# A change to a kernel

A Trainium2 kernel in raw Bass. Each change is traced through the code before it is run; then its result is given, and at the end why.

## The inputs

From the reference program:

~~~python
kernel_name = 'mk_prb_d1_jaxref_r4_14a4fa'
~~~

The reference program's inputs, by name, type and shape:

~~~text
L0_attn_x: float32 [1, 4096, 256]
L0_attn_in_proj_w: float32 [1024, 256]
L0_attn_conv_w: float32 [512, 1, 4]
L0_attn_conv_b: float32 [512]
L0_attn_x_proj_w: float32 [544, 512]
L0_attn_dt_proj_w: float32 [512, 512]
L0_attn_dt_proj_b: float32 [512]
L0_attn_A_log: float32 [512, 16]
L0_attn_D: float32 [512]
L0_attn_out_proj_w: float32 [256, 512]
L0_ffn_gate_w: float32 [256, 8]
L0_ffn_w1: float32 [8, 256, 1024]
L0_ffn_w2: float32 [8, 1024, 256]
~~~

## The kernel

This version passes the check below. Parts that the changes do not touch are left out, as marked.

~~~python
from contextlib import ExitStack
import numpy as np
import concourse.bass as bass
from concourse import mybir
ALU = mybir.AluOpType
ACT = mybir.ActivationFunctionType
F32 = mybir.dt.float32
F32R = mybir.dt.float32r
I32 = mybir.dt.int32
AX_X = mybir.AxisListType.X
P = 128
L = 4096
D = 256
KD = D // P
DI = 512
CT = DI // P
S = 16
TAPS = 4
T = 256
NCH = L // T
TT = T // P
NT = L // P
SQ = 4
NQ = S // SQ
STEPS = CT * NQ
E = 8
F = 1024
FT = F // P
HF = F // 2
SLOTS = 72
GROUPS = NCH // 2
GS = 2 * STEPS
GM = SLOTS // (GROUPS - 2)
BLOCK_AT = [m * GS // GM for m in range(GM - 1)] + [GS - 4]
FOLD_FROM = GS - 4
AHEAD = 2
EPS = 1e-5
SP_CUT = 30.0
PJ_X, PJ_OUT, PJ_Z, PJ_DT, PJ_BC, PJ_SPREAD = 8, 10, 11, 13, 15, 16
PJ_HEAD = 15
def pj_index(J, r):
    if isinstance(J, int) and J == 0 and r < PJ_OUT:
        return PJ_HEAD + r
    if isinstance(J, int) and J >= NCH - 1 and r == PJ_OUT:
        return PJ_HEAD - 1 + 24 * (NCH - 1) + PJ_X + J - (NCH - 1)
    return PJ_HEAD - 1 + 24 * J + r
def pj_ahead(J, r):
    if isinstance(J, int) and J == 0:
        return {PJ_X: 0, PJ_X + 1: 1, PJ_Z: 2, PJ_Z + 1: 3, PJ_DT: 4, PJ_DT + 1: 5, PJ_BC: 6}.get(r, r - PJ_SPREAD + 7)
    return pj_index(J - 1, r)
def spread_use(J, q, i):
    if q < 2:
        return pj_ahead(J, PJ_SPREAD + 4 * q + i)
    return pj_index(J, 4 * (q - 2) + i)
def wait(eng, sem, value):
    if isinstance(value, int) and value <= 0:
        return
    eng.wait_ge(sem, value)
def mamba_moe_kernel(nc, x, in_wT, conv_w, conv_b, xp_w, bc_wT, dt_wT, dt_b, A_log, D_skip, out_wT,
                     gate_w, w1, w2, out):
    with ExitStack() as ctx:
        def sb(name, shape, dt=F32):
            return ctx.enter_context(nc.sbuf_tensor(name, shape, dt))
        def sem(name):
            return ctx.enter_context(nc.semaphore(name))
        xnT_d = nc.dram_tensor("xnT_d", [NCH, P, KD * T], F32, kind="Internal").ap()
        rows_d = nc.dram_tensor("rows_d", [(SLOTS + 8) * P, D], F32, kind="Internal").ap()
        yrows_d = nc.dram_tensor("yrows_d", [SLOTS * P, D], F32, kind="Internal").ap()
        mix_d = nc.dram_tensor("mix_d", [L, D], F32, kind="Internal").ap()
        w2s = sb("w2s", [P, E * FT * D])
        w1s = sb("w1s", [P, 3, KD, HF])
        w_in = sb("w_in", [P, KD, 2 * DI])
        w_dt = sb("w_dt", [P, CT, DI])
        w_bc = sb("w_bc", [P, CT, P])
        w_out = sb("w_out", [P, CT, D])
        ident = sb("ident", [P, P])
        pick = sb("pick", [P, 2 * S], F32R)
        a_neg = sb("a_neg", [P, CT, S])
# ... lines 79 to 81 left out
        dskip = sb("dskip", [P, CT])
        gw = sb("gw", [P, KD, E])
        bc = sb("bc", [P, 2, S, T])
        xnT = sb("xnT", [P, KD, T])
        xres = sb("xres", [P, TT, D])
        xraw = sb("xraw", [P, CT, TAPS - 1 + T])
# ... lines 88 to 95 left out
        bcr = sb("bcr", [P, T], F32R)
        xs = sb("xs", [P, 3, D])
        xsT = sb("xsT", [P, KD, P])
        hT = sb("hT", [P, FT, P])
        pos = sb("pos", [P, 2, NT], I32)
        wgt = sb("wgt", [P, 2, NT])
        slot_e = sb("slot_e", [P, SLOTS + AHEAD], I32)
        xc = dx
        xnT_all = w2s[:, 0:L * KD].rearrange("p (j k t) -> p j k t", k=KD, t=T)
        xn_all = w2s[:, L * KD:].rearrange("p (n d) -> p n d", d=D)
        xw_tmp = delta.rearrange("p a c t -> p (a c t)").rearrange("p (c j) -> p c j", c=CT)
        dtw_tmp = dx.rearrange("p a c t -> p (a c t)").rearrange("p (c j) -> p c j", c=CT)
        w1s_flat = w1s.rearrange("p r k f -> p (r k f)")
        hT_flat = hT.rearrange("p f n -> p (f n)")
        zeros = w1s_flat[:, 0:8 * D]
        stats = w1s_flat[:, 8 * D:8 * D + 6 * NT].rearrange("p (n k) -> p n k", k=6)
# ... lines 112 to 124 left out
        hs = ctx.enter_context(nc.psum_tensor("hs", [P, 2, SQ * T], F32))
        ysum = ctx.enter_context(nc.psum_tensor("ysum", [P, 512], F32))
        pj = ctx.enter_context(nc.psum_tensor("pj", [P, 512], F32))
        m0 = ctx.enter_context(nc.psum_tensor("m0", [P, 512], F32))
        m1 = ctx.enter_context(nc.psum_tensor("m1", [P, 512], F32))
        def hs_bank(J):
            return hs[:, J // 2 % 2, 512 * (J % 2):512 * (J % 2) + 512]
# ... lines 132 to 154 left out
        ys_out = [sem(f"ys_out{i}") for i in range(3)]
        xsT_full, xsT_ready, h_full, h_act, y_full, y_ready = (
            sem("xsT_full"), sem("xsT_ready"), sem("h_full"), sem("h_act"), sem("y_full"), sem("y_ready"))
        pick_in = [sem(f"pick_in{i}") for i in range(4)]
        mix_in = [sem(f"mix_in{i}") for i in range(4)]
        fin_half, fin_ready = sem("fin_half"), sem("fin_ready")
        fin_out = [sem(f"fin_out{i}") for i in range(4)]
        x_t = x.rearrange("(n p) d -> p n d", p=P)
        mix_t = mix_d.rearrange("(n p) d -> p n d", p=P)
        out_t = out.rearrange("(n p) d -> p n d", p=P)
        rows_t = rows_d.rearrange("(n p) d -> n p d", p=P)
        yrows_t = yrows_d.rearrange("(n p) d -> n p d", p=P)
        N_W = 12
        N_CONST = 6
        block = ctx.enter_context(nc.Block())
        @block.sync
        def _(sp):
            for i in range(8):
                nc.sync.dma_start(xn_all[:, 4 * i:4 * i + 4, :], x_t[:, 4 * i:4 * i + 4, :]).then_inc(x_load[i], 16)
            sp.wait_ge(w_load, 16 * N_W)
            for J in range(NCH):
                sp.wait_ge(head_Tcopy, J + 1)
                nc.sync.dma_start(xnT_d[J], xnT_all[:, J].rearrange("p k t -> p (k t)")).then_inc(head_Tstore, 16)
            sp.wait_ge(zero_ready, 1)
            zview = rows_d.rearrange("(b p r) d -> b p (r d)", p=P, r=8)
            for b in range(SLOTS // 8 + 1):
                nc.sync.dma_start(zview[b], zeros).then_inc(zero_stored, 16)
            sp.wait_ge(head_Tstore, 16 * NCH)
            def load_xnT(J):
                nc.sync.dma_start(xnT[:].rearrange("p k t -> p (k t)"),
                                  xnT_d[bass.ds(J, 1), :, :].rearrange("o p n -> (o p) n")).then_inc(xnT_in, 16)
            def expert_of(slot):
                return sp.value_load(slot_e[0:1, bass.ds(slot, 1)], min_val=0, max_val=E - 1)
            def load_w1(e, hf, ring):
                nc.sync.dma_start(w1s[:, ring].rearrange("p k f -> p (k f)"),
                                  w1[bass.ds(2 * e + hf, 1), :, :].rearrange("o p n -> (o p) n")).then_inc(w1_in[ring], 16)
            def load_rows(slot, ring):
                nc.sync.dma_start(xs[:, ring, :], rows_t[bass.ds(slot, 1), :, :].rearrange("o p d -> (o p) d")
                                  ).then_inc(xs_in[ring], 16)
            def load_w2(e):
                nc.sync.dma_start(w2s[:, e * FT * D:(e + 1) * FT * D], w2[e]).then_inc(w2_load, 16)
            def load_mix(n):
                b = n % 4
                sp.wait_ge(mix_out, 16 * (n // TT + 1))
                if n == 0:
                    for r in range(3):
                        sp.wait_ge(w1_in[r], 16 * (2 * SLOTS // 3 + 1))
                    sp.wait_ge(h_full, 2 * SLOTS + 2)
                wait(sp, fin_out[b], 16 * (n // 4))
                nc.sync.dma_start(fin[:, 3 * b, :], mix_t[:, n, :]).then_inc(mix_in[b], 16)
            def store_out(n):
                sp.wait_ge(fin_ready, n + 1)
                nc.sync.dma_start(out_t[:, n, :], fin[:, 3 * (n % 4), :]).then_inc(fin_out[n % 4], 16)
            load_xnT(1)
            sp.wait_ge(gate_done, NT)
            for e in range(E // 2):
                load_w2(e)
            def body(g, first=False, last=False):
                blocks = not (first or last)
                for kk in range(GS):
                    ci, k = kk // STEPS, kk % STEPS
                    J = 2 * g + ci
                    if k == 8 and not last:
                        sp.wait_ge(pj_full, pj_index(J, PJ_Z + 1) + 1)
                        load_xnT(J + 2)
                    if k == 7:
                        if not (first and ci == 0):
                            sp.wait_ge(pj_free, pj_index(J, PJ_OUT) + 1)
                            nc.sync.dma_start(mix_t[:, bass.ds(TT * (J - 1), TT), :], xres[:]).then_inc(mix_out, 16)
                    if k == 10:
                        wait(sp, mix_out, 16 * J)
                        nc.sync.dma_start(xres[:], x_t[:, bass.ds(TT * J, TT), :]).then_inc(xres_in, 16)
                    if blocks:
                        for m in range(GM):
                            block_io(g, kk, m)
                    if last:
                        if kk >= 4:
                            store_out(kk - 4)
                        if kk < NT - TT:
                            load_mix(kk)
            def block_io(g, kk, m):
                slot = GM * (g - 1) + m
                if kk == BLOCK_AT[m] + 1:
                    e, e_next = expert_of(slot + 1), expert_of(slot + 2)
                    sp.wait_ge(h_full, 2 * slot + 3)
                    load_w1(e, 1, (2 * m + 3) % 3)
                    sp.wait_ge(h_full, 2 * slot + 4)
                    load_w1(e_next, 0, (2 * m + 4) % 3)
                    sp.wait_ge(ys_out[(m + 2) % 3], 16 * (4 * (g - 1) + (m + 2) // 3 + 1))
                    load_rows(slot + 2, (m + 2) % 3)
                if kk == BLOCK_AT[m] + 3:
                    sp.wait_ge(y_ready, slot + 2)
                    nc.sync.dma_start(yrows_t[bass.ds(slot, 1), :, :].rearrange("o p d -> (o p) d"),
                                      xs[:, m % 3, :]).then_inc(ys_out[m % 3], 16)
            body(0, first=True)
            sp.wait_ge(route_ready, 1)
            e = expert_of(0)
            load_w1(e, 0, 0)
            load_w1(e, 1, 1)
            load_w1(expert_of(1), 0, 2)
            sp.wait_ge(scattered, 16 * 2 * NT)
            load_rows(0, 0)
            load_rows(1, 1)
            for r in range(3):
                sp.sem_inc(ys_out[r], 16)
            for e in range(E // 2, E):
                load_w2(e)
            with sp.Fori(1, GROUPS - 1) as g:
                body(g)
            body(GROUPS - 1, last=True)
            sp.wait_ge(pj_free, pj_index(NCH, PJ_OUT) + 1)
            nc.sync.dma_start(mix_t[:, TT * (NCH - 1):TT * NCH, :], xres[:]).then_inc(mix_out, 16)
            for n in range(NT - TT, NT):
                load_mix(n)
            for n in range(NT - 4, NT):
                store_out(n)
            for b in range(4):
                sp.wait_ge(fin_out[b], 16 * NT // 4)
            for r in range(AHEAD):
                sp.wait_ge(xs_in[r], 16 * (SLOTS // 3 + 1))
        @block.gpsimd
        def _(pool):
            nc.gpsimd.memset(zeros, 0.0).then_inc(zero_ready, 1)
            nc.gpsimd.memset(ident[:], 0.0)
            nc.gpsimd.memset(half[:, 0, 0:2 * P], 0.0)
            nc.gpsimd.memset(pickf, 0.0).then_inc(const_ready, 1)
            pool.wait_ge(const_ready, 1)
            nc.gpsimd.affine_select(out=ident[:], in_=ident[:], compare_op=ALU.not_equal, fill=1.0, base=0,
                                    pattern=[[-1, P]], channel_multiplier=1)
            nc.gpsimd.affine_select(out=upper, in_=upper, compare_op=ALU.is_ge, fill=1.0, base=0,
                                    pattern=[[-1, P]], channel_multiplier=1)
            nc.gpsimd.memset(ones, 1.0).then_inc(const_ready, 1)
            nc.gpsimd.affine_select(out=pickf, in_=pickf, compare_op=ALU.not_equal, fill=1.0, base=0,
                                    pattern=[[-1, 2 * S]], channel_multiplier=1).then_inc(const_ready, 1)
            pool.wait_ge(const_ready, 3)
            nc.gpsimd.affine_select(out=pickf, in_=pickf, compare_op=ALU.not_equal, fill=1.0, base=-2 * S,
                                    pattern=[[-1, 2 * S]], channel_multiplier=1).then_inc(const_ready, 1)
            nc.gpsimd.iota(em8i, pattern=[[1, E]], base=-E, channel_multiplier=0).then_inc(const_ready, 1)
            nc.gpsimd.iota(sloti, pattern=[[1, SLOTS]], base=0, channel_multiplier=0).then_inc(const_ready, 1)
            def scatter(n, c):
                nc.gpsimd.indirect_dma_start(
                    out=rows_d, out_offset=bass.IndirectOffsetOnAxis(ap=pos[:, c, n:n + 1], axis=0),
                    in_=xn_all[:, n, :], in_offset=None).then_inc(scattered, 16)
            def gather(n):
                b = n % 4
                wait(pool, fin_ready, n - 3)
                for c in range(2):
                    nc.gpsimd.indirect_dma_start(
                        out=fin[:, 3 * b + 1 + c, :], out_offset=None, in_=yrows_d,
                        in_offset=bass.IndirectOffsetOnAxis(ap=pos[:, c, n:n + 1], axis=0)).then_inc(pick_in[b], 16)
            def make_u(g, kk):
                ci, k = kk // STEPS, kk % STEPS
                J, c, q = 2 * g + ci, k // NQ, k % NQ
                K = GS * g + kk
                if k == 0:
                    pool.wait_ge(dx_ready, J + 1)
                if c == 0:
                    pool.wait_ge(pj_free, spread_use(J, q, 1) + 1)
                wait(pool, scan_done, K - 1)
                nc.gpsimd.tensor_tensor(
                    u[:, kk % 2, :].rearrange("p (s t) -> p s t", s=SQ),
                    dx[:, ci, c, :].unsqueeze(1).broadcast_to([P, SQ, T]),
                    bc[:, 0, SQ * q:SQ * q + SQ, :], ALU.mult).then_inc(u_done, 1)
            def halve(g, kk):
                K = GS * g + kk
                pool.wait_ge(mul_done, K + 1)
                if not (isinstance(K, int) and K < GS):
                    pool.wait_ge(sum_done, K - 3)
                nc.gpsimd.tensor_tensor(half[:, kk % 4, :], prod[:, kk % 2, 0:SQ * T // 2],
                                        prod[:, kk % 2, SQ * T // 2:SQ * T], ALU.add).then_inc(half_done, 1)
            def gate(g, ci, c):
                J = 2 * g + ci
                pool.wait_ge(y_skip, CT * J + c + 1)
                nc.gpsimd.tensor_tensor(gz[:, ci % 2, c, :], xin[:, ci % 2, c, :], gz[:, ci % 2, c, :],
                                        ALU.mult).then_inc(gated, 1)
            def body(g, first=False, last=False):
                for kk in range(GS):
                    if not (last and kk == GS - 1):
                        make_u(g if kk < GS - 1 else g + 1, (kk + 1) % GS)
                    if kk == 0 and not first:
                        halve(g - 1, GS - 1)
                    if kk > 0 and not last and not (first and kk - 1 < FOLD_FROM):
                        halve(g, kk - 1)
                    if (first or last) and kk % 4 == 1 and not (first and kk == 1):
                        gate(g, (kk - 5) // STEPS, (kk // 4 - 1) % CT)
                    if not (first or last) and kk % 4 == 3:
                        gate(g, (kk - 7) // STEPS, (kk // 4 - 1) % CT)
                    if first and kk >= 4:
                        if kk == 4:
                            pool.wait_ge(route_ready, 1)
                            pool.wait_ge(zero_stored, 16 * (SLOTS // 8 + 1))
                        for i in range(3 * (kk - 4), min(3 * (kk - 3), 2 * NT)):
                            scatter(i // 2, i % 2)
                    if last and kk == 1:
                        for r in range(3):
                            pool.wait_ge(ys_out[r], 16 * (SLOTS // 3 + 1))
                            pool.wait_ge(w1_in[r], 16 * (2 * SLOTS // 3 + 1))
                    if last and kk >= 1:
                        gather(kk - 1)
# ... lines 354 to 361 left out
        def _(act):
            def load(dst, src, s=w_load):
                nc.scalar.dma_start(dst, src).then_inc(s, 16)
# ... lines 365 to 379 left out
            def copy_T(J):
                act.wait_ge(head_T, J + 1)
                nc.scalar.activation(xnT_all[:, J].rearrange("p k t -> p (k t)"), hs_bank(J), ACT.Copy
                                     ).then_inc(head_Tcopy, 1)
            def copy_wm(jt):
                act.wait_ge(wm_full, jt + 1)
                nc.scalar.activation(w_dt[:, jt, :], (m0, m1)[jt % 2][:], ACT.Copy).then_inc(wm_free, 1)
            def copy_x(J, pair):
                act.wait_ge(pj_full, pj_ahead(J, PJ_X + pair) + 1)
                if pair == 0:
                    act.wait_ge(halo_ready, J + 1)
                nc.scalar.activation(xraw[:, 2 * pair:2 * pair + 2, TAPS - 1:],
                                     pj[:].rearrange("p (c t) -> p c t", c=2), ACT.Copy).then_inc(pj_free, 1)
            def silus(J, ci):
                for pair in range(2):
                    act.wait_ge(pj_full, pj_ahead(J, PJ_Z + pair) + 1)
                    nc.scalar.activation(gz[:, ci, 2 * pair:2 * pair + 2, :],
                                         pj[:].rearrange("p (c t) -> p c t", c=2), ACT.Silu).then_inc(pj_free, 1)
                for c in range(CT):
                    act.wait_ge(conv_done, CT * J + c + 1)
                    nc.scalar.activation(xin[:, ci, c, :], xc[:, ci, c, :], ACT.Silu,
                                         bias=cb[:, c:c + 1]).then_inc(xin_ready, 1)
                nc.scalar.preload_act_table_set("natural_log_exp_and_others")
            def softplus(J, par):
                act.wait_ge(sp_min, J + 1)
                nc.scalar.activation(xc[:, par], xc[:, par], ACT.Exp).then_inc(sp_exp, 1)
                act.wait_ge(sp_exp, J + 1)
                nc.scalar.activation(xc[:, par], xc[:, par], ACT.Ln, bias=1.0).then_inc(sp_ln, 1)
            def spread_copy(J, q, first=False):
                for i in range(4):
                    act.wait_ge(pj_full, spread_use(J, q, i) + 1)
                    if i == 0 and not first:
                        act.wait_ge(u_done, STEPS * (J - 1) + STEPS - NQ + q + 1)
                        act.wait_ge(mul_done, STEPS * (J - 1) + STEPS - NQ + q + 1)
                    s0 = SQ * q + 2 * (i % 2)
                    nc.scalar.activation(bc[:, i // 2, s0:s0 + 2, :].rearrange("p s t -> p (s t)"),
                                         pj[:], ACT.Copy).then_inc(pj_free, 1)
            def decay(g, kk):
                ci, k = kk // STEPS, kk % STEPS
                J, c, q = 2 * g + ci, k // NQ, k % NQ
                if k == 0:
                    act.wait_ge(delta_ready, J + 1)
                wait(act, mul_done, GS * g + kk - 1)
                for s in range(SQ):
                    ins = nc.scalar.activation(hs[:, kk % 2, s * T:(s + 1) * T], delta[:, ci, c, :], ACT.Exp,
                                               scale=a_neg[:, c, SQ * q + s:SQ * q + s + 1])
                ins.then_inc(exp_done, 1)
# ... lines 427 to 445 left out
            def body(g, first=False, last=False):
                for kk in range(GS):
                    ci, k = kk // STEPS, kk % STEPS
                    J = 2 * g + ci
                    if not (last and kk == GS - 1):
                        decay(g if kk < GS - 1 else g + 1, (kk + 1) % GS)
                    if first and kk == 2:
                        act.wait_ge(gap_ready, 1)
                        nc.scalar.activation(small[3], small[3], ACT.Exp).then_inc(gap_exp, 1)
                    prep = not (last and ci == 1)
                    if k < 2:
                        spread_copy(J, 2 + k, first and ci == 0)
                    if prep:
                        if k == 2 or k == 3:
                            copy_x(J + 1, k - 2)
                        if k == 7:
                            silus(J + 1, 1 - ci)
                        if k == 11:
                            softplus(J + 1, 1 - ci)
                        if k >= 14:
                            spread_copy(J + 1, k - 14)
                    for m in range(GM):
                        if not (first or last) and kk == BLOCK_AT[m] + 1:
                            slot = GM * (g - 1) + m
                            act.wait_ge(y_full, slot + 1)
                            for hf in range(2):
                                act.wait_ge(h_full, 2 * slot + hf + 3)
                                nc.scalar.activation(
                                    hT[:, 4 * hf:4 * hf + 4, :].rearrange("p f n -> p (f n)"),
                                    (m1, m0)[hf][:], ACT.Gelu_apprx_tanh).then_inc(h_act, 1)
                            nc.scalar.preload_act_table_set("natural_log_exp_and_others")
            act.sem_inc(h_act, 2)
            body(0, first=True)
            with act.Fori(1, GROUPS - 1) as g:
# ... lines 480 to 482 left out
        def _(dve):
# ... lines 484 to 497 left out
            def then(ins):
                count[0] += 1
                ins.then_inc(rt, 1)
                dve.wait_ge(rt, count[0])
# ... lines 502 to 509 left out
            with dve.Fori(0, NT // 4) as i:
                for j in range(4):
                    row = xn_all[:, bass.ds(4 * i + j, 1), :].rearrange("p o d -> p (o d)")
                    nc.vector.tensor_scalar(row, row, mv[:, bass.ds(4 * i + j, 1), 0:1].rearrange("p o k -> p (o k)"),
                                            rstd[:, bass.ds(4 * i + j, 1)], ALU.subtract, ALU.mult
                                            ).then_inc(xn_ready, 1)
            def v(i):
                return w1s_flat[:, D * i:D * i + NT * E].rearrange("p (n e) -> p n e", e=E)
            lg = m1[:, 0:NT * E].rearrange("p (n e) -> p n e", e=E)
            shape = [P, NT, E]
            em8_b = em8.unsqueeze(1).broadcast_to(shape)
            def over_e(a):
                return a.unsqueeze(2).broadcast_to(shape)
# ... lines 523 to 539 left out
            def place():
# ... lines 541 to 544 left out
                dve.wait_ge(prefix_ready, 1)
                below = m0[:, 0:256].rearrange("p (n e) -> p n e", e=E)
                total = m0[:, 256:512].rearrange("p (n e) -> p n e", e=E)
                for e in range(E):
                    ins = nc.vector.tensor_tensor_scan(v(6)[:, :, e], ones[:, 0:NT], total[:, :, e], 0.0, ALU.mult, ALU.add)
# ... lines 550 to 587 left out
            def copy_delta(J, ci, pair):
                dve.wait_ge(pj_full, pj_ahead(J, PJ_DT + pair) + 1)
                for j in range(2):
                    c = 2 * pair + j
                    ins = nc.vector.tensor_scalar(delta[:, ci, c, :], pj[:, T * j:T * j + T], dtb[:, c:c + 1], None,
                                                  ALU.add)
                ins.then_inc(pj_free, 1)
            def cut(J, ci):
                dve.wait_ge(pj_free, pj_ahead(J, PJ_DT + 1) + 1)
                nc.vector.tensor_scalar(xc[:, ci], delta[:, ci], SP_CUT, None, ALU.min).then_inc(sp_min, 1)
            def split_bc(J):
                dve.wait_ge(pj_full, pj_ahead(J, PJ_BC) + 1)
                nc.vector.tensor_copy(bcr[:], pj[:, 0:T]).then_inc(bcr_round, 1)
                dve.wait_ge(bcr_round, J + 1)
                ins = nc.vector.tensor_tensor(bcr[2 * S:4 * S, :], pj[2 * S:4 * S, 0:T],
                                              bcr[2 * S:4 * S, :].bitcast(F32), ALU.subtract)
                ins.then_inc(pj_free, 1)
            def finish_delta(J, ci):
                dve.wait_ge(sp_ln, J + 1)
                nc.vector.tensor_tensor(delta[:, ci], delta[:, ci], xc[:, ci], ALU.max).then_inc(delta_ready, 1)
                dve.wait_ge(delta_ready, J + 1)
                nc.vector.tensor_tensor(dx[:, ci], delta[:, ci], xin[:, ci], ALU.mult).then_inc(dx_ready, 1)
            def skip_term(g, ci, c):
                J = 2 * g + ci
                dve.wait_ge(sum_done, STEPS * J + NQ * c + NQ)
                nc.vector.scalar_tensor_tensor(out=xin[:, ci % 2, c, :], in0=xin[:, ci % 2, c, :], scalar=dskip[:, c:c + 1],
                                               in1=ysum[:, 0:T], op0=ALU.mult, op1=ALU.add).then_inc(y_skip, 1)
            def add_experts(n):
                b = n % 4
                acc = fin[:, 3 * b, :]
                dve.wait_ge(mix_in[b], 16 * (n // 4 + 1))
                dve.wait_ge(pick_in[b], 32 * (n // 4 + 1))
                nc.vector.scalar_tensor_tensor(out=acc, in0=fin[:, 3 * b + 1, :], scalar=wgt[:, 0, n:n + 1], in1=acc,
                                               op0=ALU.mult, op1=ALU.add).then_inc(fin_half, 1)
                dve.wait_ge(fin_half, n + 1)
                nc.vector.scalar_tensor_tensor(out=acc, in0=fin[:, 3 * b + 2, :], scalar=wgt[:, 1, n:n + 1], in1=acc,
                                               op0=ALU.mult, op1=ALU.add).then_inc(fin_ready, 1)
            def add_x(J):
                dve.wait_ge(pj_full, pj_index(J + 1, PJ_OUT) + 1)
                dve.wait_ge(xres_in, 16 * (J + 1))
                ins = nc.vector.tensor_tensor(xres[:].rearrange("p n d -> p (n d)"), pj[:],
                                              xres[:].rearrange("p n d -> p (n d)"), ALU.add)
                ins.then_inc(pj_free, 1)
            conv(0, 0, 0, True)
            conv(0, 0, 1)
            dve.wait_ge(a_exp, 1)
            nc.vector.tensor_scalar(a_neg[:], a_neg[:], -1.0, None, ALU.mult).then_inc(a_ready, 1)
            copy_delta(0, 0, 0)
            copy_delta(0, 0, 1)
            cut(0, 0)
            split_bc(0)
            finish_delta(0, 0)
            def body(g, first=False, last=False):
                blocks = not (first or last)
                for kk in range(GS):
                    ci, k = kk // STEPS, kk % STEPS
                    J, c, q = 2 * g + ci, k // NQ, k % NQ
                    K = GS * g + kk
                    prep = not (last and ci == 1)
                    dve.wait_ge(exp_done, K + 1)
                    dve.wait_ge(u_done, K + 1)
                    at_zero = first and ci == 0
                    if not at_zero:
                        dve.wait_ge(carry_saved, K - STEPS + 1)
                    for s in range(SQ):
                        h = hs[:, kk % 2, s * T:(s + 1) * T]
                        start = 0.0 if at_zero else carry[:, c, SQ * q + s:SQ * q + s + 1]
                        ins = nc.vector.tensor_tensor_scan(h, h, u[:, kk % 2, s * T:(s + 1) * T], start, ALU.mult, ALU.add)
                    ins.then_inc(scan_done, 1)
                    if (first or last) and kk % 4 == 1 and not (first and kk == 1):
                        skip_term(g, (kk - 5) // STEPS, (kk // 4 - 1) % CT)
                    if not (first or last) and kk % 4 == 3:
                        skip_term(g, (kk - 7) // STEPS, (kk // 4 - 1) % CT)
                    if first and kk == 1:
                        choose()
                    if first and kk == 2:
                        place()
                    if k == 5 and not at_zero:
                        add_x(J - 1)
                    if prep:
                        if k == 4 or k == 5:
                            conv(J + 1, 1 - ci, k - 4)
                        if k == 8 or k == 10:
                            copy_delta(J + 1, 1 - ci, (k - 8) // 2)
                        if k == 10:
                            cut(J + 1, 1 - ci)
                        if k == 11:
                            split_bc(J + 1)
                        if k == 13:
                            finish_delta(J + 1, 1 - ci)
                    for m in range(GM):
                        if blocks and kk == BLOCK_AT[m]:
                            slot = GM * (g - 1) + m
                            dve.wait_ge(xsT_full, slot + 1)
                            dve.wait_ge(h_full, 2 * slot + 2)
                            nc.vector.tensor_copy(xsT[:].rearrange("p k n -> p (k n)"), m0[:, 0:KD * P]
                                                  ).then_inc(xsT_ready, 1)
                    if last and kk >= 3:
                        add_experts(kk - 3)
                    dve.wait_ge(scan_done, K + 1)
                    nc.vector.tensor_copy(carry[:, c, SQ * q:SQ * q + SQ],
                                          hs[:, kk % 2, :].rearrange("p (s t) -> p s t", s=SQ)[:, :, T - 1]
                                          ).then_inc(carry_saved, 1)
                    if c == 0:
                        dve.wait_ge(pj_free, spread_use(J, q, 3) + 1)
                    if blocks or (first and kk - 2 >= FOLD_FROM) or (last and kk < 2):
                        dve.wait_ge(half_done, K - 1 - FOLD_FROM)
                    else:
                        wait(dve, sum_done, K - 1)
                    nc.vector.tensor_tensor(prod[:, kk % 2, :], hs[:, kk % 2, :],
                                            bc[:, 1, SQ * q:SQ * q + SQ, :].rearrange("p s t -> p (s t)"),
                                            ALU.mult).then_inc(mul_done, 1)
                    for m in range(GM):
                        if blocks and kk == BLOCK_AT[m] + 2:
                            slot = GM * (g - 1) + m
                            dve.wait_ge(y_full, slot + 2)
                            nc.vector.tensor_copy(xs[:, m % 3, :], m1[:, 0:D]).then_inc(y_ready, 1)
            dve.sem_inc(y_ready, 1)
            body(0, first=True)
            with dve.Fori(1, GROUPS - 1) as g:
                body(g)
            body(GROUPS - 1, last=True)
            skip_term(GROUPS - 1, 1, CT - 1)
            add_x(NCH - 1)
            for n in range(GS - 3, NT):
                add_experts(n)
        @block.tensor
        def _(pe):
            def head_transpose(J):
                wait(pe, head_Tcopy, J - 3)
                for tt in range(TT):
                    pe.wait_ge(xn_ready, TT * J + tt + 1)
                    for kd in range(KD):
                        ins = nc.tensor.transpose(hs_bank(J)[:, kd * T + tt * P:kd * T + tt * P + P],
                                                  xn_all[:, TT * J + tt, kd * P:kd * P + P], ident[:])
                ins.then_inc(head_T, 1)
            def merge(jt):
                wait(pe, wm_free, jt - 1)
                for it in range(CT):
                    ins = nc.tensor.matmul((m0, m1)[jt % 2][:], xw_tmp[:, it, P * jt:P * jt + P], dtw_tmp[:, it, :],
                                           start=(it == 0), stop=(it == CT - 1))
                ins.then_inc(wm_full, 1)
            def logits(n):
                if n == 0:
                    pe.wait_ge(head_Tcopy, NCH)
                    pe.wait_ge(wm_free, CT)
                for kd in range(KD):
                    ins = nc.tensor.matmul(m1[:, E * n:E * n + E], xnT_all[:, n // TT, kd, P * (n % TT):P * (n % TT) + P],
                                           gw[:, kd, :], start=(kd == 0), stop=(kd == KD - 1))
                ins.then_inc(gate_done, 1)
            def prefixes():
                pe.wait_ge(mask_ready, 1)
                mask = w1s_flat[:, 5 * D:5 * D + NT * E]
                nc.tensor.matmul(m0[:, 0:256], upper, mask, start=True, stop=True)
                nc.tensor.matmul(m0[:, 256:512], ones, mask, start=True, stop=True).then_inc(prefix_ready, 1)
            def in_proj(J, r, m):
                wait(pe, pj_free, pj_ahead(J, r))
                rows = xnT
                if isinstance(J, int) and J == 0:
                    rows = xnT_all[:, 0]
                elif m == 0:
                    pe.wait_ge(xnT_in, 16 * J)
                for j in range(2):
                    for kd in range(KD):
                        ins = nc.tensor.matmul(pj[:, T * j:T * j + T], w_in[:, kd, P * (m + j):P * (m + j + 1)],
                                               rows[:, kd, :], start=(kd == 0), stop=(kd == KD - 1))
                ins.then_inc(pj_full, 1)
            def delta_proj(J, ci, pair):
                wait(pe, pj_free, pj_ahead(J, PJ_DT + pair))
                if pair == 0:
                    pe.wait_ge(xin_ready, CT * (J + 1))
                for j in range(2):
                    e0 = P * (2 * pair + j)
                    for c in range(CT):
                        ins = nc.tensor.matmul(pj[:, T * j:T * j + T], w_dt[:, c, e0:e0 + P], xin[:, ci, c, :],
                                               start=(c == 0), stop=(c == CT - 1))
                ins.then_inc(pj_full, 1)
            def bc_proj(J, ci):
                wait(pe, pj_free, pj_ahead(J, PJ_BC))
                for c in range(CT):
                    ins = nc.tensor.matmul(pj[:, 0:T], w_bc[:, c, :], xin[:, ci, c, :],
                                           start=(c == 0), stop=(c == CT - 1))
                ins.then_inc(pj_full, 1)
            def spread(J, q, i):
                wait(pe, pj_free, spread_use(J, q, i))
                for j in range(2):
                    row = S * (i // 2) + SQ * q + 2 * (i % 2) + j
                    ins = nc.tensor.matmul(pj[:, T * j:T * j + T], pick[:, row:row + 1].broadcast_to([P, P]), bcr[:],
                                           start=True, stop=True)
                ins.then_inc(pj_full, 1)
            def out_proj(J, ci):
                wait(pe, pj_free, pj_index(J + 1, PJ_OUT))
                pe.wait_ge(gated, CT * (J + 1))
                for tt in range(TT):
                    for c in range(CT):
                        ins = nc.tensor.matmul(pj[:, D * tt:D * tt + D], gz[:, ci, c, P * tt:P * tt + P], w_out[:, c, :],
                                               start=(c == 0), stop=(c == CT - 1))
                ins.then_inc(pj_full, 1)
            def sum_states(g, kk, folded):
                K = GS * g + kk
                q = kk % NQ
                if folded:
                    pe.wait_ge(half_done, K - FOLD_FROM + 1)
                else:
                    pe.wait_ge(mul_done, K + 1)
                if q == 0:
                    wait(pe, y_skip, 2 * CT * g + kk // NQ)
                n = 2 if folded else 4
                for j in range(n):
                    src = half[:, kk % 4, T * j:T * j + T] if folded else prod[:, kk % 2, T * j:T * j + T]
                    ins = nc.tensor.matmul(ysum[:, 0:T], ident[:], src,
                                           start=(q == 0 and j == 0), stop=(q == NQ - 1 and j == n - 1))
                ins.then_inc(sum_done, 1)
            def block_T(g, m):
                slot = GM * (g - 1) + m
                pe.wait_ge(xs_in[m % 3], 16 * (4 * (g - 1) + m // 3 + 1))
                pe.wait_ge(h_act, 2 * slot + 2)
                for kd in range(KD):
                    ins = nc.tensor.transpose(m0[:, P * kd:P * kd + P], xs[:, m % 3, P * kd:P * kd + P], ident[:])
                ins.then_inc(xsT_full, 1)
            def block_h(g, m, i):
                slot = GM * (g - 1) + m
                hf = i // 2
                if i == 0:
                    pe.wait_ge(y_ready, slot + 1)
                    pe.wait_ge(xsT_ready, slot + 1)
                hi = 2 * m + hf
                if i % 2 == 0:
                    pe.wait_ge(w1_in[hi % 3], 16 * (8 * (g - 1) + hi // 3 + 1))
                for f in (2 * (i % 2), 2 * (i % 2) + 1):
                    for kd in range(KD):
                        ins = nc.tensor.matmul((m1, m0)[hf][:, P * f:P * f + P], w1s[:, hi % 3, kd, P * f:P * f + P],
                                               xsT[:, kd, :], start=(kd == 0), stop=(kd == KD - 1))
                if i % 2 == 1:
                    ins.then_inc(h_full, 1)
            def block_y(g, m, i, e):
                slot = GM * (g - 1) + m
                if i == 0:
                    pe.wait_ge(h_act, 2 * slot + 4)
                for f in (2 * i, 2 * i + 1):
                    ins = nc.tensor.matmul(m1[:, 0:D], hT[:, f, :], w2s[:, bass.ds(e * (FT * D) + f * D, D)],
                                           start=(f == 0), stop=(f == FT - 1))
                if i == 3:
                    ins.then_inc(y_full, 1)
            def block_quarter(g, kk, i, e):
                for m in range(GM):
                    if kk == BLOCK_AT[m] + 1:
                        block_h(g, m, i)
                    if kk == BLOCK_AT[m] + 2:
                        block_y(g, m, i, e)
            pe.wait_ge(const_ready, N_CONST)
            pe.wait_ge(w_first, 32)
            head_transpose(0)
            pe.wait_ge(head_Tcopy, 1)
            in_proj(0, PJ_X, 0)
            head_transpose(1)
            head_transpose(2)
            in_proj(0, PJ_X + 1, 2)
            head_transpose(3)
            head_transpose(4)
            in_proj(0, PJ_Z, 4)
            pe.wait_ge(w_load, 16 * N_W)
            for jt in range(CT):
                merge(jt)
            in_proj(0, PJ_Z + 1, 6)
            for J in range(5, NCH):
                head_transpose(J)
            delta_proj(0, 0, 0)
            for n in range(4):
                logits(n)
            delta_proj(0, 0, 1)
            for n in range(4, 8):
                logits(n)
            bc_proj(0, 0)
            pe.wait_ge(pick_ready, 1)
            for i in range(8):
                for n in range(8 + 3 * i, 11 + 3 * i):
                    logits(n)
                if i == 0:
                    pe.wait_ge(pj_free, pj_ahead(0, PJ_BC) + 1)
                spread(0, i // 4, i % 4)
            def body(g, first=False, last=False):
                blocks = not (first or last)
                for kk in range(GS):
                    ci, k = kk // STEPS, kk % STEPS
                    J = 2 * g + ci
                    prep = not (last and ci == 1)
                    e = None
                    if blocks:
                        for m in range(GM):
                            if kk == BLOCK_AT[m] + 2:
                                e = pe.value_load(slot_e[0:1, bass.ds(GM * (g - 1) + m, 1)], min_val=0, max_val=E - 1)
                    if first and kk == 2:
                        prefixes()
                    if blocks:
                        for m in range(GM):
                            if kk == BLOCK_AT[m]:
                                block_T(g, m)
                    for i in range(4):
                        if k < 2:
                            spread(J, 2 + k, i)
                        if prep and k >= 14:
                            spread(J + 1, k - 14, i)
                        if blocks:
                            block_quarter(g, kk, i, e)
                    if prep and (k == 2 or k == 3):
                        in_proj(J + 1, PJ_X + k - 2, 2 * (k - 2))
                    if k == 5 and not (first and ci == 0):
                        out_proj(J - 1, 1 - ci)
                    if prep:
                        if k == 6:
                            in_proj(J + 1, PJ_Z, 4)
                        if k == 7:
                            in_proj(J + 1, PJ_Z + 1, 6)
                        if k == 8 or k == 10:
                            delta_proj(J + 1, 1 - ci, (k - 8) // 2)
                        if k == 11:
                            bc_proj(J + 1, 1 - ci)
                    if blocks:
                        if kk < 3:
                            sum_states(g - 1, kk - 3 + GS, True)
                        else:
                            sum_states(g, kk - 3, True)
                    if first:
                        if 1 <= kk <= FOLD_FROM:
                            sum_states(g, kk - 1, False)
                        if kk - 3 >= FOLD_FROM:
                            sum_states(g, kk - 3, True)
                    if last:
                        if kk == 0:
                            sum_states(g - 1, GS - 3, True)
                            sum_states(g - 1, GS - 2, True)
                        if kk == 1:
                            sum_states(g - 1, GS - 1, True)
                        if kk >= 1:
                            sum_states(g, kk - 1, False)
            pe.sem_inc(h_full, 2)
            pe.sem_inc(y_full, 1)
            body(0, first=True)
            pe.wait_ge(w2_load, 16 * E)
            with pe.Fori(1, GROUPS - 1) as g:
                body(g)
            body(GROUPS - 1, last=True)
            sum_states(GROUPS - 1, GS - 1, False)
            out_proj(NCH - 1, 1)
_INS = {
    "x": (L, D), "in_wT": (D, 2 * DI), "conv_w": (DI, 1, TAPS), "conv_b": (DI,), "xp_w": (DI, DI),
    "bc_wT": (DI, 2 * S), "dt_wT": (DI, DI), "dt_b": (DI,), "A_log": (DI, S), "D_skip": (DI,),
    "out_wT": (DI, D), "gate_w": (D, E), "w1": (2 * E, P, KD * HF), "w2": (E, P, FT * D),
}
def kernel(L0_attn_x, L0_attn_in_proj_w, L0_attn_conv_w, L0_attn_conv_b, L0_attn_x_proj_w, L0_attn_dt_proj_w,
           L0_attn_dt_proj_b, L0_attn_A_log, L0_attn_D, L0_attn_out_proj_w, L0_ffn_gate_w, L0_ffn_w1, L0_ffn_w2):
    import concourse.bacc as bacc
    from concourse.bass_utils import run_bass_kernel_spmd
    w1 = np.asarray(L0_ffn_w1).reshape(E, KD, P, 2, HF).transpose(0, 3, 2, 1, 4).reshape(2 * E, P, KD * HF)
    w2 = np.asarray(L0_ffn_w2).reshape(E, FT, P, D).transpose(0, 2, 1, 3).reshape(E, P, FT * D)
    xp = np.asarray(L0_attn_x_proj_w)
    arrays = {
        "x": np.asarray(L0_attn_x).reshape(L, D), "in_wT": np.asarray(L0_attn_in_proj_w).T,
        "conv_w": L0_attn_conv_w, "conv_b": L0_attn_conv_b, "xp_w": xp[:DI], "bc_wT": xp[DI:].T,
        "dt_wT": np.asarray(L0_attn_dt_proj_w).T, "dt_b": L0_attn_dt_proj_b, "A_log": L0_attn_A_log,
        "D_skip": L0_attn_D, "out_wT": np.asarray(L0_attn_out_proj_w).T, "gate_w": L0_ffn_gate_w, "w1": w1, "w2": w2,
    }
    arrays = {k: np.ascontiguousarray(a) for k, a in arrays.items()}
    nc = bacc.Bacc("TRN2", target_bir_lowering=False, num_devices=1)
    aps = [nc.dram_tensor(k, shape, F32, kind="ExternalInput").ap() for k, shape in _INS.items()]
    out = nc.dram_tensor("out", (L, D), F32, kind="ExternalOutput").ap()
    mamba_moe_kernel(nc, *aps, out)
    r = run_bass_kernel_spmd(nc, [arrays], core_ids=[0])
    return r.results[0]["out"].reshape(1, L, D)
~~~

## The check

Each version is built for the chip and then run in the instruction-level simulator with its race detector on. The run must end, and the outputs must be finite and agree with the reference within bounds. A version can fail by a data race, a semaphore race, a deadlock, NaN or inf, wrong values, a read of memory that it has not written, or a refusal by the build. The simulator fills memory that was never written with NaN and refuses most reads of bytes that still belong to an earlier tile.

## Change 1, to the kernel above

~~~diff
--- before.py
+++ after.py
@@ -226,13 +226,17 @@
                         nc.sync.dma_start(xres[:], x_t[:, bass.ds(TT * J, TT), :]).then_inc(xres_in, 16)
                     if blocks:
                         for m in range(GM):
-                            block_io(g, kk, m)
+                            block_loads(g, kk, m)
+                        for m in range(GM):
+                            store_block(g, kk, m)
+                        for m in range(GM):
+                            block_rows(g, kk, m)
                     if last:
                         if kk >= 4:
                             store_out(kk - 4)
                         if kk < NT - TT:
                             load_mix(kk)
-            def block_io(g, kk, m):
+            def block_loads(g, kk, m):
                 slot = GM * (g - 1) + m
                 if kk == BLOCK_AT[m] + 1:
                     e, e_next = expert_of(slot + 1), expert_of(slot + 2)
@@ -240,8 +244,13 @@
                     load_w1(e, 1, (2 * m + 3) % 3)
                     sp.wait_ge(h_full, 2 * slot + 4)
                     load_w1(e_next, 0, (2 * m + 4) % 3)
+            def block_rows(g, kk, m):
+                slot = GM * (g - 1) + m
+                if kk == BLOCK_AT[m] + 1:
                     sp.wait_ge(ys_out[(m + 2) % 3], 16 * (4 * (g - 1) + (m + 2) // 3 + 1))
                     load_rows(slot + 2, (m + 2) % 3)
+            def store_block(g, kk, m):
+                slot = GM * (g - 1) + m
                 if kk == BLOCK_AT[m] + 3:
                     sp.wait_ge(y_ready, slot + 2)
                     nc.sync.dma_start(yrows_t[bass.ds(slot, 1), :, :].rearrange("o p d -> (o p) d"),
@@ -680,7 +689,7 @@
                             slot = GM * (g - 1) + m
                             dve.wait_ge(xsT_full, slot + 1)
                             dve.wait_ge(h_full, 2 * slot + 2)
-                            nc.vector.tensor_copy(xsT[:].rearrange("p k n -> p (k n)"), m0[:, 0:KD * P]
+                            nc.vector.tensor_copy(xsT[:].rearrange("p k n -> p (k n)"), m1[:, 0:KD * P]
                                                   ).then_inc(xsT_ready, 1)
                     if last and kk >= 3:
                         add_experts(kk - 3)
@@ -701,7 +710,7 @@
                         if blocks and kk == BLOCK_AT[m] + 2:
                             slot = GM * (g - 1) + m
                             dve.wait_ge(y_full, slot + 2)
-                            nc.vector.tensor_copy(xs[:, m % 3, :], m1[:, 0:D]).then_inc(y_ready, 1)
+                            nc.vector.tensor_copy(xs[:, m % 3, :], m0[:, 0:D]).then_inc(y_ready, 1)
             dve.sem_inc(y_ready, 1)
             body(0, first=True)
             with dve.Fori(1, GROUPS - 1) as g:
@@ -801,16 +810,17 @@
             def block_T(g, m):
                 slot = GM * (g - 1) + m
                 pe.wait_ge(xs_in[m % 3], 16 * (4 * (g - 1) + m // 3 + 1))
-                pe.wait_ge(h_act, 2 * slot + 2)
+                pe.wait_ge(h_act, 2 * slot + 1)
                 for kd in range(KD):
-                    ins = nc.tensor.transpose(m0[:, P * kd:P * kd + P], xs[:, m % 3, P * kd:P * kd + P], ident[:])
+                    ins = nc.tensor.transpose(m1[:, P * kd:P * kd + P], xs[:, m % 3, P * kd:P * kd + P], ident[:])
                 ins.then_inc(xsT_full, 1)
             def block_h(g, m, i):
                 slot = GM * (g - 1) + m
                 hf = i // 2
                 if i == 0:
+                    pe.wait_ge(xsT_ready, slot + 1)
+                if i == 2:
                     pe.wait_ge(y_ready, slot + 1)
-                    pe.wait_ge(xsT_ready, slot + 1)
                 hi = 2 * m + hf
                 if i % 2 == 0:
                     pe.wait_ge(w1_in[hi % 3], 16 * (8 * (g - 1) + hi // 3 + 1))
@@ -825,7 +835,7 @@
                 if i == 0:
                     pe.wait_ge(h_act, 2 * slot + 4)
                 for f in (2 * i, 2 * i + 1):
-                    ins = nc.tensor.matmul(m1[:, 0:D], hT[:, f, :], w2s[:, bass.ds(e * (FT * D) + f * D, D)],
+                    ins = nc.tensor.matmul(m0[:, 0:D], hT[:, f, :], w2s[:, bass.ds(e * (FT * D) + f * D, D)],
                                            start=(f == 0), stop=(f == FT - 1))
                 if i == 3:
                     ins.then_inc(y_full, 1)
@@ -883,13 +893,6 @@
                         for m in range(GM):
                             if kk == BLOCK_AT[m]:
                                 block_T(g, m)
-                    for i in range(4):
-                        if k < 2:
-                            spread(J, 2 + k, i)
-                        if prep and k >= 14:
-                            spread(J + 1, k - 14, i)
-                        if blocks:
-                            block_quarter(g, kk, i, e)
                     if prep and (k == 2 or k == 3):
                         in_proj(J + 1, PJ_X + k - 2, 2 * (k - 2))
                     if k == 5 and not (first and ci == 0):
@@ -903,6 +906,13 @@
                             delta_proj(J + 1, 1 - ci, (k - 8) // 2)
                         if k == 11:
                             bc_proj(J + 1, 1 - ci)
+                    for i in range(4):
+                        if k < 2:
+                            spread(J, 2 + k, i)
+                        if prep and k >= 14:
+                            spread(J + 1, k - 14, i)
+                        if blocks:
+                            block_quarter(g, kk, i, e)
                     if blocks:
                         if kk < 3:
                             sum_states(g - 1, kk - 3 + GS, True)
~~~

### Trace

1. Hunks in order.
 - SP body: `block_io` becomes three passes, `block_loads`, `store_block`, `block_rows`. They touch w1s rings, xs rings, `w1_in`, `ys_out`, `xs_in`, `h_full`, `y_ready`.
 - DVE: the xsT copy reads m1, not m0. The y copy reads m0, not m1.
 - PE `block_T`: writes m1, and waits `h_act` 2·slot+1 instead of 2·slot+2.
 - PE `block_h`: the `xsT_ready` wait stays at i==0, and the `y_ready` wait moves to i==2.
 - PE `block_y`: writes m0.
 - PE body: the spread/quarter loop moves below in_proj, out_proj, delta_proj and bc_proj.

2. Constants: GROUPS = 8, GS = 32, GM = 72 // 6 = 12. BLOCK_AT = 0, 2, 5, 8, 10, 13, 16, 18, 21, 24, 26, 28. T runs at those kk, h at +1, y at +2, the store at +3. The last store is at kk 31, inside the group.

3. Does the SP order lose the store that a row load waits for? Rows for slot+2 go to ring (m+2)%3, last held by slot m−1. The wait is `ys_out[(m + 2) % 3], 16 * (4 * (g - 1) + (m + 2) // 3 + 1)`. For g=1, m=1, that is ring 0, value 32: the initial 16 plus slot 0's store. Store 0 is at kk 3, and m=1's rows are also at kk 3. The store pass precedes the rows pass, so the store is issued first. The same coincidence occurs for m = 4, 7, 10, 11. Where the gap is 3 (m=2: store of 1 at kk 5, rows at 6), the store is earlier. For m=0, g=2: ring 2, value 16·5 = 80, meaning the initial increment and slots 2, 5, 8, 11; store 11 was at kk 31. Satisfiable.

4. Loads now precede the store at kk 3. They wait `h_full` 2·1+3 = 5 and 6, the two halves of slot 1. Could slot 1's h need store 0? Its second half waits `y_ready` 2, which is DVE's copy of slot 0's y at kk 2, not the DMA. T of slot 1 needs `xs_in[1]` 16, given by the prologue's `load_rows(1, 1)`. A later case, T of slot m+1, needs rows issued with m−1, before that point. No cycle. The w1 ring conditions are unchanged: ring (2m+3)%3 held hi=2m, released by `h_full` 2·slot+3; ring (2m+4)%3 held hi=2m+1, released by 2·slot+4.

5. Is m1 free at T? Its users are now T, the xsT copy, h half 0 and Gelu half 0 (`(m1, m0)[hf]`). `act.sem_inc(h_act, 2)` plus two per slot makes 2·slot+1 equal 2 + 2(slot−1) + 1, the half-0 Gelu of slot−1. For slot 1 the value is 3. Gelu half 1 may still be reading m0 then, but T writes the other bank. Since only ACT raises `h_act` and its Gelus run in program order, count 3 cannot come from any other instruction. For slot 0 the wait of 1 is met by the initial 2.

6. Do h half 0 and the xsT copy collide on m1? The copy waits `xsT_full` slot+1; h at i==0 waits `xsT_ready` slot+1. Writing xsT itself is held by `dve.wait_ge(h_full, 2 * slot + 2)`, the end of both halves of slot−1. Closed both ways. The Trainium skill's PSUM page makes any two engines in one bank and quadrant an error even at disjoint columns, so whole-bank ordering is what counts here, and these waits give it.

7. m0: users are h half 1, Gelu half 1, y, the y copy. h half 1 starts at i==2 after `y_ready` slot+1; with the initial 1, slot 1 waits for 2, the copy of slot 0's y. Gelu half 1 waits `h_full` 2·slot+4. y waits `h_act` 2·slot+4, so both Gelus of the slot have finished. The y copy waits `y_full` slot+2. Each transfer of the bank has its wait.

8. At kk 2, T of slot 1 precedes y of slot 0 in PE order. T writes m1 after h_act 3; y writes m0 after h_act 4. DVE at kk 2 copies xsT from m1, then y from m0, while PE may write the other bank. Could DVE's y read meet PE's next write? h half 0 of slot 1 at kk 3 goes to m1; m0 is reached only at i==2. Across groups: T of slot 12 at kk 0 of g=2 waits 25 = 2+22+1, after slot 11's y at kk 30. Fine.

9. Did the early `y_ready` wait protect something else at i==0 and 1? Those matmuls read w1s and xsT and write m1, none touched by the y copy, which reads m0 and writes xs[m%3]. That xs ring was read by T of its own slot, finished before its `y_full`. hT is guarded by ACT's `y_full` slot+1. Nothing is left bare.

10. Accumulation groups: T, then four h groups in m1; four h groups, then y in m0. Each group ends before another starts in its bank. y's quarters interleave only with spreads in pj. No `first_mm` lands inside an open group, so the page's bit-clearing hazard does not arise.

11. First use of m0 and m1 in g=1 follows the logits and prefixes. choose and place are partly left out, as is the `route_ready` increment. The printed chain is SP waiting `route_ready`, then all of `scattered`, then `load_rows`, then `xs_in[0]` before T. The former T into m0 hung on the same chain, and m0's prefixes are consumed by place, after choose. m1's first writer is now T rather than h, so the logits reads must be complete before T; m0 gains DVE's `xsT_ready` after place. The unseen lines are not guessed at.

12. PE body move: does the order of pj users change? Spreads run at k 0, 1, 14, 15; the projections at k 2 to 11. They never share a kk, so pj indices stay 0–7, 8, 9, 10, 11–15, 16–23.

13. Could a projection now ahead of a block quarter deadlock? Each one's needs in a middle group:
 - k=2: ACT's spread_copy at k=1. k=3: copy_x at k=2; ACT's last earlier Gelu is kk 1.
 - k=5: pj_free from copy_x at k=3, placed before that kk's Gelu, and `gated` from kk 3. That gate follows skip_term, needing `sum_done` 16J, provided by PE at k=2.
 - k=6: DVE's add_x at k=5, placed before the xsT copy; the y copy before it is kk 4.
 - k=7: the first silu at ACT's k=7, after the Gelu of kk 6, whose h quarters were issued in PE kk 6. Its preceding decay needs mul_done through kk 6 only.
 - k=8: silus of k=7. k=10: copy_delta at k=8, after DVE's y copy at kk 7. k=11: copy_delta at k=10, before DVE's y copy of kk 10.
 For ci=1 (kk 18 to 27) the neighbours are h at 17, 19, 22, 25, 27 and y at 18, 20, 23, 26; each needed consumer again sits before the same kk's block step. No wait points to a quarter that PE has yet to issue.

14. `e` is loaded before the loop and only moves earlier relative to block_y. sum_states stays after the quarters. In first and last groups `blocks` is false, so the move changes no PE order. Final counts (`h_full` 146, `ys_out` 16·25) are unaffected.

15. Weighing: no fault found. The riskiest new access is T's write of m1 before the previous slot's second Gelu and y; `pe.wait_ge(h_act, 2 * slot + 1)` closes it, with `xsT_ready` and the moved `y_ready` covering the following writes. The remaining doubt is the unprinted routing code. The forecast is a pass.

Verdict before the run: it passes the check (chance of passing: 92 in 100).

### Result

The version passed the check.

## Why change 1 passed

A near version deadlocked:

~~~text
DeadlockException: Deadlock detected!
simulate(): machine quiescent with 11 timeline(s) still parked — deadlock:
  Core 0: SP waits for an instruction of its own.
  The program has branches, so an instruction said to be still to come may never run.
  Core 0: SP is stuck at I-8456 (FusedRegOps, just before kernel.py:192): ys_out0 (Sem166) is 16 and must be >= 32. SP I-308 (DMACopy, kernel.py:251) would add 16, but comes 3 instructions after this wait, on the same engine; 3 more instructions would add to it.
[cut]
~~~

From that version to this one:

~~~diff
--- before.py
+++ after.py
@@ -230,4 +230,6 @@
                         for m in range(GM):
                             store_block(g, kk, m)
+                        for m in range(GM):
+                            block_rows(g, kk, m)
                     if last:
                         if kk >= 4:
@@ -243,4 +245,7 @@
                     sp.wait_ge(h_full, 2 * slot + 4)
                     load_w1(e_next, 0, (2 * m + 4) % 3)
+            def block_rows(g, kk, m):
+                slot = GM * (g - 1) + m
+                if kk == BLOCK_AT[m] + 1:
                     sp.wait_ge(ys_out[(m + 2) % 3], 16 * (4 * (g - 1) + (m + 2) // 3 + 1))
                     load_rows(slot + 2, (m + 2) % 3)
@@ -676,5 +681,5 @@
                         if k == 10:
                             cut(J + 1, 1 - ci)
-                        if k == 12:
+                        if k == 11:
                             split_bc(J + 1)
                         if k == 13:
@@ -703,5 +708,5 @@
                                             ALU.mult).then_inc(mul_done, 1)
                     for m in range(GM):
-                        if blocks and kk == BLOCK_AT[m] + 3:
+                        if blocks and kk == BLOCK_AT[m] + 2:
                             slot = GM * (g - 1) + m
                             dve.wait_ge(y_full, slot + 2)
~~~

The easiest break is on SP, where the store of one block and the row load of a later block fall in the same `kk`. For g=1, m=1 both come at kk 3. `block_rows` waits `ys_out[(m + 2) % 3]` for 16·(0 + 1 + 1) = 32, but only 16 has been added, by `sp.sem_inc(ys_out[r], 16)`. The missing 16 is the completion of slot 0's store, which the same queue issues at kk 3. The version holds because the loop calling `store_block(g, kk, m)` stands before the loop calling `block_rows(g, kk, m)`.

In the near version the wait and `load_rows` were still inside the loads pass, ahead of the store pass. Its message says this: `ys_out0` is 16 and must be at least 32, and SP's own DMACopy that would add 16 comes later on SP. The rule comes from the code and the message: a queue cannot pass a wait whose increment only its own later instruction gives.

The bank exchange holds separately. `pe.wait_ge(h_act, 2 * slot + 1)` frees m1 for the transposes. The `y_ready` wait at i == 2 frees m0 for the second half of h. The near version also differs in the places of `split_bc` and the y copy; the printed part of its message names neither.

The trace in hindsight. The forecast was right. Step 3 decided it: wait value 32, slot 0's store and m=1's rows both at kk 3, "The store pass precedes the rows pass". Recounted, the coincidences are m = 1, 4, 7, 10 and 11, as stated. The bank counts (25 for slot 12, 3 for slot 1), the pj order and the finals 146 and 16·25 also recount. Step 11 rested partly on left-out lines (choose, place, the `route_ready` increment). The pass settles that doubt, and the one over projections now ahead of block quarters, for the simulator only; a run on the chip is not run.

To carry over. When one helper on an in-order queue is split into passes, find each trip where a wait and the same queue's instruction that feeds it share an iteration, and check that the feeding pass is issued first.
